# Earlier first-block keys and queries in the attention prologue: five staging slots, a one-lot lookahead in the weight split, and reordered prologue steps on three engines

A Trainium2 kernel in raw Bass, reviewed for correctness before it was run.

## The reference

~~~python
import numpy as np
import jax
import jax.numpy as jnp
def _softmax(x, axis=-1):
    return jax.nn.softmax(x, axis=axis)
def _gelu(x):
    return jax.nn.gelu(x, approximate=True)
def _silu(x):
    return jax.nn.silu(x)
def _sigmoid(x):
    return jax.nn.sigmoid(x)
def _layernorm(x, axis=-1, eps=1e-05):
    m = jnp.mean(x, axis=axis, keepdims=True)
    v = jnp.var(x, axis=axis, keepdims=True)
    return (x - m) / jnp.sqrt(v + eps)
def _scatter_add(tgt, idx, src, axis=0):
    return tgt.at[idx].add(src)
def _segment_sum(src, seg, n):
    return jax.ops.segment_sum(src, seg, n)
kernel_name = 'mk_xattn_ffn_d1_seqx_r4_7472c3'
def setup_inputs(seed: int=0):
    np.random.seed(seed)
    _w = jnp.asarray
    def _rec_inputs():
        import jax
        import jax.numpy as jnp
        _rk = jax.random.key(seed)
        x = -0.0003929 + 0.9999 * jax.random.normal(jax.random.fold_in(_rk, 1), (64, 128, 512), jnp.float32)
        _lenS = 128 - jax.random.randint(jax.random.fold_in(_rk, 7), (64,), 0, max(1, 128 // 4) + 1, jnp.int32)
        _lenS2 = 128 - jax.random.randint(jax.random.fold_in(_rk, 8), (64,), 0, max(1, 128 // 4) + 1, jnp.int32)
        _ctx_2048P = jax.random.normal(jax.random.fold_in(_rk, 11), (64, 16, 512), jnp.float32)
        _ctx_2048c = jax.random.dirichlet(jax.random.fold_in(_rk, 511), 0.3 * jnp.ones((16,), jnp.float32), (64, 128))
        _ctx_2048t = jnp.einsum('bsk,bkd->bsd', _ctx_2048c, _ctx_2048P)
        _ctx_2048t = _ctx_2048t * jax.lax.rsqrt(jnp.mean(jnp.square(_ctx_2048t)) + 1e-12) * 0.953939
        ctx_2048 = 4.13588e-05 + 0.999923 * (_ctx_2048t + 0.3 * jax.random.normal(jax.random.fold_in(_rk, 611), (64, 128, 512), jnp.float32))
        return (x, ctx_2048)
    x, ctx_2048 = _rec_inputs()
    def _L0_xattn_setup():
        import jax, jax.numpy as jnp
        import numpy as np
        HIDDEN = 512
        N_HEADS = 16
        N_KV_HEADS = 4
        HEAD_DIM = 128
        EPS = 1e-06
        def rms_norm(x, w, eps=EPS):
            xf = x.astype(jnp.float32)
            var = jnp.mean(xf * xf, axis=-1, keepdims=True)
            return w * (xf * jax.lax.rsqrt(var + eps)).astype(x.dtype)
        key = jax.random.key(seed)
        ks = jax.random.split(key, 8)
        B, S, S_ENC = (4, 512, 256)
        inner = N_HEADS * HEAD_DIM
        kv_dim = N_KV_HEADS * HEAD_DIM
        s = 0.02
        return {'hidden_states': jax.random.normal(ks[0], (B, S, HIDDEN), jnp.float32), 'encoder_hidden_states': jax.random.normal(ks[1], (B, S_ENC, HIDDEN), jnp.float32), 'Wq': jax.random.normal(ks[2], (HIDDEN, inner), jnp.float32) * s, 'Wk': jax.random.normal(ks[3], (HIDDEN, kv_dim), jnp.float32) * s, 'Wv': jax.random.normal(ks[4], (HIDDEN, kv_dim), jnp.float32) * s, 'Wo': jax.random.normal(ks[5], (inner, HIDDEN), jnp.float32) * s, 'q_norm_w': jnp.ones((HEAD_DIM,), jnp.float32), 'k_norm_w': jnp.ones((HEAD_DIM,), jnp.float32)}
    _L0_xattn_all = _L0_xattn_setup()
    _L0_xattn_in = {k: v for k, v in _L0_xattn_all.items() if k in ('Wq', 'Wk', 'Wv', 'Wo', 'q_norm_w', 'k_norm_w')}
    del _L0_xattn_all
    def _L0_ffn_setup():
        import jax, jax.numpy as jnp
        import numpy as np
        import math
        NUM_EXPERTS = 12
        TOP_K = 2
        CAP_FACTOR = 1.25
        key = jax.random.key(seed)
        k0, k1, k2, k3, k4 = jax.random.split(key, 5)
        B, S, H, F = (4, 1024, 512, 64)
        hidden_states = jax.random.normal(k0, (B, S, H), jnp.float32)
        gate_w = jax.random.normal(k1, (NUM_EXPERTS, H), jnp.float32) * 0.02
        w1 = jax.random.normal(k2, (NUM_EXPERTS, F, H), jnp.float32) * 0.02
        w2 = jax.random.normal(k3, (NUM_EXPERTS, H, F), jnp.float32) * 0.02
        w3 = jax.random.normal(k4, (NUM_EXPERTS, F, H), jnp.float32) * 0.02
        return dict(hidden_states=hidden_states, gate_w=gate_w, w1=w1, w2=w2, w3=w3)
    _L0_ffn_all = _L0_ffn_setup()
    _L0_ffn_in = {k: v for k, v in _L0_ffn_all.items() if k in ('gate_w', 'w1', 'w2', 'w3')}
    del _L0_ffn_all
    return {'x': x, 'ctx_2048': ctx_2048, 'L0_xattn_Wq': _L0_xattn_in['Wq'], 'L0_xattn_Wk': _L0_xattn_in['Wk'], 'L0_xattn_Wv': _L0_xattn_in['Wv'], 'L0_xattn_Wo': _L0_xattn_in['Wo'], 'L0_xattn_q_norm_w': _L0_xattn_in['q_norm_w'], 'L0_xattn_k_norm_w': _L0_xattn_in['k_norm_w'], 'L0_ffn_gate_w': _L0_ffn_in['gate_w'], 'L0_ffn_w1': _L0_ffn_in['w1'], 'L0_ffn_w2': _L0_ffn_in['w2'], 'L0_ffn_w3': _L0_ffn_in['w3']}
def reference(x, ctx_2048, L0_xattn_Wq, L0_xattn_Wk, L0_xattn_Wv, L0_xattn_Wo, L0_xattn_q_norm_w, L0_xattn_k_norm_w, L0_ffn_gate_w, L0_ffn_w1, L0_ffn_w2, L0_ffn_w3):
    import jax
    import jax.numpy as jnp
    def _L0_xattn_ref(hidden_states, encoder_hidden_states, Wq, Wk, Wv, Wo, q_norm_w, k_norm_w):
        import jax, jax.numpy as jnp
        import numpy as np
        HIDDEN = 512
        N_HEADS = 16
        N_KV_HEADS = 4
        HEAD_DIM = 128
        EPS = 1e-06
        def rms_norm(x, w, eps=EPS):
            xf = x.astype(jnp.float32)
            var = jnp.mean(xf * xf, axis=-1, keepdims=True)
            return w * (xf * jax.lax.rsqrt(var + eps)).astype(x.dtype)
        B, S, _ = hidden_states.shape
        S_enc = encoder_hidden_states.shape[1]
        groups = N_HEADS // N_KV_HEADS
        scale = 1.0 / HEAD_DIM ** 0.5
        q = (hidden_states @ Wq).reshape(B, S, N_HEADS, HEAD_DIM)
        k = (encoder_hidden_states @ Wk).reshape(B, S_enc, N_KV_HEADS, HEAD_DIM)
        v = (encoder_hidden_states @ Wv).reshape(B, S_enc, N_KV_HEADS, HEAD_DIM)
        q = rms_norm(q, q_norm_w)
        k = rms_norm(k, k_norm_w)
        k = jnp.repeat(k, groups, axis=2)
        v = jnp.repeat(v, groups, axis=2)
        scores = jnp.einsum('bqhd,bkhd->bhqk', q, k) * scale
        probs = jax.nn.softmax(scores, axis=-1)
        out = jnp.einsum('bhqk,bkhd->bqhd', probs, v)
        out = out.reshape(B, S, N_HEADS * HEAD_DIM)
        return out @ Wo
    def _L0_ffn_ref(hidden_states, gate_w, w1, w2, w3):
        import jax, jax.numpy as jnp
        import numpy as np
        import math
        NUM_EXPERTS = 12
        TOP_K = 2
        CAP_FACTOR = 1.25
        B, S, H = hidden_states.shape
        T = B * S
        E = gate_w.shape[0]
        cap = math.ceil(T / E * CAP_FACTOR)
        x = hidden_states.reshape(T, H)
        logits = x @ gate_w.T
        probs = jax.nn.softmax(logits, axis=-1)
        rw, sel = jax.lax.top_k(probs, TOP_K)
        rw = rw / rw.sum(axis=-1, keepdims=True)
        ar_cap = jnp.arange(cap)
        ar_flat = jnp.arange(TOP_K * T, dtype=jnp.int32)
        def per_expert(e, we1, we2, we3):
            mask = sel.T == e
            fm = mask.ravel()
            pos = jnp.cumsum(fm) - 1
            slot_idx = jnp.where(fm & (pos < cap), pos, cap)
            buf = jnp.zeros(cap + 1, jnp.int32).at[slot_idx].set(ar_flat)
            flat = buf[:cap]
            valid = ar_cap < fm.sum()
            tok = flat % T
            slot = flat // T
            xs = x[tok]
            h = jax.nn.silu(xs @ we1.T * (xs @ we3.T)) @ we2.T
            w = jnp.where(valid, rw[tok, slot], 0.0)
            return (tok, h * w[:, None])
        toks, contribs = jax.vmap(per_expert)(jnp.arange(E), w1, w2, w3)
        out = jnp.zeros((T, H), x.dtype).at[toks.ravel()].add(contribs.reshape(-1, H))
        return out.reshape(B, S, H)
    x = x + _L0_xattn_ref(_layernorm(x, axis=-1), ctx_2048, L0_xattn_Wq, L0_xattn_Wk, L0_xattn_Wv, L0_xattn_Wo, L0_xattn_q_norm_w, L0_xattn_k_norm_w)
    x = x + _L0_ffn_ref(_layernorm(x, axis=-1), L0_ffn_gate_w, L0_ffn_w1, L0_ffn_w2, L0_ffn_w3)
    return x
_drawn_inputs = setup_inputs
def setup_inputs(seed=0):
    import zlib
    import numpy as np
    out = dict(_drawn_inputs(seed))
    spreads = {'L0_xattn_q_norm_w': (1.0, 0.6), 'L0_xattn_k_norm_w': (1.0, 0.6)}
    factors = {'L0_ffn_gate_w': 6.026, 'L0_ffn_w1': 5.738, 'L0_ffn_w2': 5.652, 'L0_ffn_w3': 5.732}
    for name, (base, spread) in spreads.items():
        noise = np.random.default_rng([zlib.crc32(name.encode()), seed]).standard_normal(out[name].shape)
        drawn = base * np.exp(spread * noise) if base else spread * noise
        out[name] = jnp.asarray(drawn.astype(out[name].dtype))
    for name, factor in factors.items():
        out[name] = (out[name] * factor).astype(out[name].dtype)
    return out
~~~

## The kernel before

This version passed the check below.

Parts that the change does not touch are left out, as marked.

~~~python
from contextlib import ExitStack
import numpy as np
import concourse.bass as bass
from concourse import mybir
from concourse.alu_op_type import AluOpType as ALU
NB, SEQ, HID = 64, 128, 512
NH, NG, HD = 16, 4, 128
HPG = NH // NG
NC = HID // 128
NU = NB * NG
T = NB * SEQ
E, F = 12, 64
CAP = -(-T * 5 // (4 * E))
NT = -(-CAP // 128)
CP = NT * 128
STRIDE = 2 * CP
LIST1 = E * STRIDE
SPARE = LIST1 + E * CP
BIG = 1 << 20
ATTN_EPS, LN_EPS = 1e-6, 1e-5
LOWEST = float(np.finfo(np.float32).min)
def experts(nc, gt, w13, w2T, out):
    f32, i32 = mybir.dt.float32, mybir.dt.int32
    ACT = mybir.ActivationFunctionType
    wait, wait_apart, sem, pb, ident, ones_b, macc, xn2_d, table_d = (gt[k] for k in (
        "wait", "wait_apart", "sem", "pb", "ident", "ones_b", "macc", "xn2_d", "table_d"))
    with ExitStack() as ctx:
        def sb(name, shape, dt=f32):
            return ctx.enter_context(nc.sbuf_tensor(name, shape, dt))
        tot, first_n = sb("tot", [128, E]), sb("first_n", [128, E], i32)
        w13_s = [sb(f"w13_{i}", [128, NC, 2 * F]) for i in range(2)]
        w2_s = [sb(f"w2_{i}", [F, HID]) for i in range(2)]
        from_i = [sb(f"from_{i}", [128, NT, 2], i32) for i in range(2)]
        to_i = [sb(f"to_{i}", [128, NT, 2], i32) for i in range(2)]
        xg = [sb(f"xg_{i}", [128, NT, HID]) for i in range(2)]
        xgT = sb("xgT", [128, NC, CP])
        h3, g13, eg, hT = (sb(nm, [F, CP]) for nm in ("h3", "g13", "eg", "hT"))
        yb = [sb(f"yb_{i}", [128, NT, HID]) for i in range(2)]
        T_B, H_B, Y_B = [pb[0], pb[1], pb[6], pb[7]], pb[2:4], pb[4:6]
# ... lines 40 to 57 left out
        HALF = [(0, 512), (512, CP)]
        CNT = [(NT + 1) // 2, NT // 2]
        PAIRS = E // 2
# ... lines 61 to 67 left out
        def _(sp):
# ... lines 69 to 95 left out
            sp.dma_start(table_d[0:E * STRIDE, :].rearrange("(e s) o -> e s o", e=E)[:, CAP:CP, :],
                         table_d[SPARE + CAP:SPARE + CP, :][None, :, :].broadcast_to([E, CP - CAP, 2])
                         ).then_inc(d_tail, 16)
            sp.wait_ge(d_tail, 16)
# ... lines 100 to 115 left out
        def _(pool):
            def gather(j, i):
                wait_apart(pool, (d_from[i], 16 * j + 16), (xg_used[i], j))
                for t in range(NT):
                    nc.gpsimd.indirect_dma_start(
                        out=xg[i][:, t, :], out_offset=None, in_=xn2_d,
                        in_offset=bass.IndirectOffsetOnAxis(ap=from_i[i][:, t, 0:1], axis=0),
                        bounds_check=T - 1, oob_is_err=False).then_inc(d_g[i], 16)
            def scatter_add(j, i):
                e = 2 * j + i
                wait_apart(pool, (d_to[i], 16 * j + 16), (d_add[1 - i], 16 * NT * (j + i)))
                for t in range(NT):
                    wait_apart(pool, (yev_done[t % 2], CNT[t % 2] * e + t // 2 + 1))
                    nc.gpsimd.indirect_dma_start(
                        out=out, out_offset=bass.IndirectOffsetOnAxis(ap=to_i[i][:, t, 0:1], axis=0),
                        in_=yb[i][:, t, :], in_offset=None, compute_op=ALU.add).then_inc(d_add[i], 16)
            for i in range(2):
                nc.gpsimd.memset(xg[i][:, :, :], 0.0).then_inc(s_z, 1)
# ... lines 134 to 149 left out
        def _(pe):
            def transposes(j, i):
                e = 2 * j + i
                pe.wait_ge(d_g[i], 16 * NT * (j + 1))
                for t in range(NT):
                    wait(pe, ev_done, NT * e + max(0, t - 3))
                    for c in range(NC):
                        tr = nc.tensor.transpose(T_B[t % 4][:, c * 128:(c + 1) * 128],
                                                 xg[i][:, t, c * 128:(c + 1) * 128], ident[:, :])
                    tr.then_inc(tr_done, 1)
            def up(j, i):
# ... lines 161 to 164 left out
                pe.wait_ge(ev_done, NT * (e + 1))
                for k, (lo, hi) in enumerate(HALF):
                    wait(pe, g_done, 2 * e)
                    for c in range(NC):
                        mm = nc.tensor.matmul(H_B[k][:, 0:hi - lo], w13_s[i][:, c, :], xgT[:, c, lo:hi],
                                              start=(c == 0), stop=(c == NC - 1))
                    mm.then_inc(h_done, 1)
            def down(j, i):
# ... lines 173 to 197 left out
        def weigh_outputs(eng, scaled, p, j, i):
            e = 2 * j + i
            wait(eng, d_to[i], 16 * j + 16)
            wait(eng, d_add[i], 16 * NT * j)
            for n, t in enumerate(range(p, NT, 2)):
                eng.wait_ge(y_done[p], CNT[p] * e + n + 1)
                scaled(yb[i][:, t, :], Y_B[p][:, :], to_i[i][:, t, 1:2].bitcast(f32)).then_inc(yev_done[p], 1)
        @block.scalar
        def _(act):
            def first_half(j, i):
                e = 2 * j + i
                wait(act, h_done, 2 * e)
                for t in range(NT):
                    act.wait_ge(tr_done, NT * e + t + 1)
                    nc.scalar.copy(xgT[:, :, t * 128:(t + 1) * 128],
                                   T_B[t % 4][:, :].rearrange("p (c t) -> p c t", c=NC)).then_inc(ev_done, 1)
                wait(act, g_done, 2 * e)
                for k, (lo, hi) in enumerate(HALF):
                    act.wait_ge(h_done, 2 * e + k + 1)
                    nc.scalar.copy(h3[:, lo:hi], H_B[k][F:2 * F, 0:hi - lo]).then_inc(h3_done, 1)
# ... lines 218 to 234 left out
        def _(dve):
            def products(j, i):
                e = 2 * j + i
                wait(dve, hs_done, e)
                for k, (lo, hi) in enumerate(HALF):
                    dve.wait_ge(h3_done, 2 * e + k + 1)
                    nc.vector.tensor_tensor(g13[:, lo:hi], H_B[k][0:F, 0:hi - lo], h3[:, lo:hi],
                                            ALU.mult).then_inc(g_done, 1)
            def silu(j, i):
                e = 2 * j + i
                dve.wait_ge(e_done, e + 1)
                nc.vector.tensor_scalar(eg[:, :], eg[:, :], 1.0, None, ALU.add).then_inc(dn_done, 1)
                dve.wait_ge(dn_done, e + 1)
                nc.vector.reciprocal(eg[:, :], eg[:, :]).then_inc(rc_done, 1)
# ... lines 249 to 251 left out
            def step(j, i, more=True):
                if more:
                    products(j + i, 1 - i)
                weigh_outputs(dve, lambda o, x, w: nc.vector.tensor_scalar(o, x, w, None, ALU.mult), 1, j, i)
                if more:
                    silu(j + i, 1 - i)
            dve.wait_ge(s_tot, 1)
            nc.vector.tensor_scalar(tot[:, :], pb[0][:, 0:E], float(CAP), None, ALU.min).then_inc(s_min, 1)
            dve.wait_ge(s_min, 1)
            nc.vector.tensor_copy(first_n[:, :], tot[:, :]).then_inc(s_n, 1)
# ... lines 262 to 270 left out
def build(nc, x, xT, cT, wq, wk, wv, wo, qw, kw, gateT, w13, w2T, out):
    f32, f32r, bf16, i32, u32 = (mybir.dt.float32, mybir.dt.float32r, mybir.dt.bfloat16,
                                 mybir.dt.int32, mybir.dt.uint32)
    ACT = mybir.ActivationFunctionType
    AX = mybir.AxisListType
    xn2_d = nc.dram_tensor("xn2_scratch", (T, HID), f32, kind="Internal").ap()
    table_d = nc.dram_tensor("token_table", (SPARE + CP, 2), i32, kind="Internal").ap()
# ... lines 278 to 298 left out
    with keep:
        def sem(name):
            return keep.enter_context(nc.semaphore(name))
        def psum(name):
            return keep.enter_context(nc.psum_tensor(name, [128, 512], f32))
        ident = keep.enter_context(nc.sbuf_tensor("ident", [128, 128], f32))
        ones_b = keep.enter_context(nc.sbuf_tensor("ones_b", [128, 128], bf16))
        macc = keep.enter_context(nc.sbuf_tensor("macc", [128, 2 * E], bf16))
        pb = [psum(f"pb{i}") for i in range(8)]
        s_table, s_const = sem("s_table_scattered"), sem("s_const")
        with ExitStack() as ctx:
            def sb(name, shape, dt=f32):
                return ctx.enter_context(nc.sbuf_tensor(name, shape, dt))
            wqp = [sb(f"wq_{p}", [128, NC, NH * HD], f32r) for p in ("hi", "lo")]
            wkvp = [sb(f"wkv_{p}", [128, 2, NC, NG * HD], f32r) for p in ("hi", "lo")]
            wop = [sb(f"wo_{p}", [128, NH, HID], f32r) for p in ("hi", "lo")]
            xp = [sb(f"x_{p}", [128, NC, 128], f32r) for p in ("hi", "lo")]
            cp = [sb(f"c_{p}", [128, NC, 128], f32r) for p in ("hi", "lo")]
            qp = [sb(f"q_{p}", [128, HPG, 128], f32r) for p in ("hi", "lo")]
            k_parts = sb("k_parts", [128, NG, 2, 128], f32r)
# ... lines 319 to 321 left out
            otp = [sb(f"ot_{p}", [128, HPG, 128], f32r) for p in ("hi", "lo")]
            work = sb("work", [128, 8, 512])
            q_nat, probs, k_nat, xn2 = (work[:, i, :] for i in range(4))
            raw, x_stat, x_res = (work[:, i, :] for i in range(4, 7))
            junk = work[:, 7, :].rearrange("p (h t) -> p h t", h=4)
            xn2T = k_nat
            tri = sb("tri", [128, 128], bf16)
            gate = sb("gate", [128, NC, E])
            iota12 = sb("iota12", [128, E])
            mean_w = sb("mean_w", [128, 128])
            sentinel = sb("sentinel", [128, NT, 2], i32)
            small = sb("small", [128, 160])
            at = [0]
            def sm(n, dt=f32):
                v = small[:, at[0]:at[0] + n]
                at[0] += n
                return v if dt is f32 else v.bitcast(dt)
            smax, nmax, psums, rsums = sm(4), sm(4), sm(4), sm(4)
            q_ssq, q_ms, q_rms = sm(4), sm(4), sm(4)
            k_ssq, k_ms, k_rms = sm(4), sm(4), sm(4)
            neghalf = sm(4)
            bn_x, mv_x, eps_x = sm(6), sm(2), sm(1)
            bn_2, mv_2, ve_2, rstd_2 = sm(6), sm(2), sm(1), sm(1)
            wqk, qw_s, kw_s = sm(1), sm(1), sm(1)
            lg, top8, idx8, idxf = sm(E), sm(8), sm(8, u32), sm(2)
            mask = sm(E, bf16)
            posm, pos2, over = sm(2 * E), sm(2), sm(2)
            dst, tokf, entry = sm(2, i32), sm(1), sm(4, i32)
            entry_t = entry.rearrange("p (k o) -> p k o", k=2)
            diff, e10, den = sm(1), sm(1), sm(1)
            list_off = sm(2)
            Q_B, V_B, S0_B, S1_B, PT_B, QT_B, OT_B, WO_B = pb
            d_w = [sem(f"d_w_stage{i}") for i in range(6)]
            d_small, d_c, d_x, d_xs, d_xr = sem("d_small"), sem("d_c"), sem("d_x"), sem("d_xs"), sem("d_xr")
            d_x1, d_xn2, d_sent = sem("d_x1_stored"), sem("d_xn2_stored"), sem("d_sentinel")
            s_mw, s_zero = sem("s_mw"), sem("s_zero")
            df_done, e10_done, den_done, w0_done, w1_done = (sem(n) for n in (
                "diff_done", "exp_diff_done", "den10_done", "w0_done", "w1_done"))
            w_mean, w_cent, w_hi, w_lo = sem("w_mean"), sem("w_centred"), sem("w_hi"), sem("w_lo")
            wqk_done = sem("wqk_done")
            c_hi, c_lo, x_hi, x_lo = sem("c_hi"), sem("c_lo"), sem("x_hi"), sem("x_lo")
            k_done, v_done, q_done = sem("k_done"), sem("v_done"), sem("q_done")
            k_cp, k_sq, k_m, k_r, k_sc, k_tr, k_hi, k_lo = (sem(n) for n in (
                "k_copied", "k_squared", "k_meansq", "k_rms", "k_scaled", "k_transposed", "k_hi", "k_lo"))
            v_hi, v_lo = sem("v_hi"), sem("v_lo")
            q_cp, q_sq, q_m, q_r, q_tr, q_hi, q_lo = (sem(n) for n in (
                "q_copied", "q_squared", "q_meansq", "q_rms", "q_transposed", "q_hi", "q_lo"))
            sc_half, s2_cp = sem("scores_half"), sem("scores_copied")
            sc_done, mx_done, nm_done, exp_done, rs_done, p_done = (sem(n) for n in (
                "scores_done", "max_done", "negmax_done", "exp_done", "rsum_done", "probs_done"))
            pt_done, pt_hi, pt_lo, ot_done, ot_hi, ot_lo = (sem(n) for n in (
                "pt_done", "pt_hi", "pt_lo", "ot_done", "ot_hi", "ot_lo"))
            wo_used, wo_done, x1_done, b2_done, mv2_done, ve2_done, r2_done, xn2_done = (sem(n) for n in (
                "wo_used", "wo_done", "x1_done", "bn2_done", "mv2_done", "ve2_done", "rstd2_done", "xn2_done"))
            bx_done, mvx_done, eps_done = sem("bnx_done"), sem("mvx_done"), sem("eps_done")
            xt_done, xt_cp, lg_done, lg_cp, t8, i8, ixf, mk = (sem(n) for n in (
                "xn2T_done", "xn2T_copied", "logits_done", "logits_copied", "top8_done", "idx8_done",
                "idxf_done", "mask_done"))
            pos_done, pm, p2, ov, ovb, d0, d1, dst_rdy, tok_i, tok_n, mac = (sem(n) for n in (
                "pos_done", "pos_masked", "pos_reduced", "over_done", "over_big", "dst_a", "dst_b",
                "dst_ready", "token_ids", "token_next", "macc_done"))
            block = ctx.enter_context(nc.Block())
            LOTS = ([("k", n) for n in range(NG)] + [("v", n) for n in range(NG)] + [("q", n) for n in range(NH)]
                    + [("o", n) for n in range(NH)])
            NLOT = len(LOTS)
            V_IN, Q_IN = 2 * NG, 2 * NG
            STAGES = (0, 1, 2, 3, 6, 7)
            NST = len(STAGES)
            def stage(l):
                flat = work[:, STAGES[l % NST], :]
                return flat if LOTS[l][0] == "o" else flat.rearrange("p (c n) -> p c n", c=NC)
            def lot_parts(l):
                kind, n = LOTS[l]
                cols = slice(n * 128, (n + 1) * 128)
                if kind in "kv":
                    return [w[:, "kv".index(kind), :, cols] for w in wkvp]
                if kind == "q":
                    return [w[:, :, cols] for w in wqp]
                return [w[:, n, :] for w in wop]
            def lot_landed(eng, l):
                eng.wait_ge(d_w[l % NST], 16 * (l // NST + 1))
            def mean_cols(n):
                return (S0_B, S1_B, PT_B, QT_B)[n % 4][:, 0:128]
            @block.sync
            def _(sp):
                sp.dma_start(gate[:, :, :], gateT).then_inc(d_small, 16)
                sp.dma_start(qw_s, qw).then_inc(d_small, 16)
                sp.dma_start(kw_s, kw).then_inc(d_small, 16)
                raw_v = raw.rearrange("p (c t) -> p c t", c=NC)
                def load_c(b):
                    wait(sp, x_lo, b)
                    sp.dma_start(raw_v, cT[b]).then_inc(d_c, 16)
                def load_x(b):
                    wait(sp, c_lo, b + 1)
                    sp.dma_start(raw_v, xT[b]).then_inc(d_x, 16)
                def load_stat(b):
                    wait(sp, bx_done, b)
                    sp.dma_start(x_stat, x[b]).then_inc(d_xs, 16)
                def load_res(b):
# ... lines 421 to 429 left out
                wq_v = wq.rearrange("(c p) n -> p c n", p=128)
                for l, (kind, n) in enumerate(LOTS):
                    if l == NG:
                        load_c(0)
# ... lines 434 to 438 left out
                    cols = slice(n * 128, (n + 1) * 128)
                    src = (wo[cols, :] if kind == "o" else wq_v[:, :, cols] if kind == "q"
                           else wkv_v["kv".index(kind)][:, :, cols])
                    sp.dma_start(stage(l), src).then_inc(d_w[l % NST], 16)
                sp.wait_ge(s_const, 1)
                sp.dma_start(table_d[LIST1:, :].rearrange("(e p t) o -> p e (t o)", p=128, t=NT),
                             sentinel[:, :, :].rearrange("p t o -> p (t o)")[:, None, :].broadcast_to(
                                 [128, E + 1, 2 * NT])).then_inc(d_sent, 16)
                sp.dma_start(out[T:T + CP, :], x.rearrange("b t n -> (b t) n")[0:CP, :]).then_inc(d_sent, 16)
                sp.wait_ge(w_lo, NLOT)
                load_res(0)
                def body(b, first=False, last=False):
# ... lines 451 to 471 left out
            def _(pe):
                pe.wait_ge(s_mw, 1)
                def mean(n):
                    l = Q_IN + n
                    lot_landed(pe, l)
                    wait(pe, w_cent, n - 3)
                    for c in range(NC):
                        mm = nc.tensor.matmul(mean_cols(n), mean_w[:, :], stage(l)[:, c, :],
                                              start=(c == 0), stop=(c == NC - 1))
                    mm.then_inc(w_mean, 1)
                PARTS = ((0, 0), (0, 1), (1, 0))
                def project(bank, lhs, rhs):
                    n = 0
                    for c in range(NC):
                        for a, b_ in PARTS:
                            mm = nc.tensor.matmul(bank[:, :], lhs[a][:, c, :], rhs[b_][:, c, :],
                                                  start=(n == 0), stop=(n == 3 * NC - 1))
                            n += 1
                    return mm
# ... lines 491 to 498 left out
                def values(b):
# ... lines 500 to 502 left out
                    project(V_B, cp, [w[:, 1, :, :] for w in wkvp]).then_inc(v_done, 1)
                def queries(b, g):
                    weights_in(b, Q_IN + HPG * (g + 1))
                    if g == 0:
# ... lines 507 to 551 left out
                def attend(b, g):
# ... lines 553 to 556 left out
                    if g == 3:
                        wait(pe, pos_read_count, b)
                    for n, (a, b_) in enumerate(PARTS):
                        mm = nc.tensor.matmul(OT_B[:, :], vp[a][:, g, :], ptp[b_][:, :, :],
                                              start=(n == 0), stop=(n == 2))
                    mm.then_inc(ot_done, 1)
                def out_project(b, g, h):
                    u = 4 * b + g
                    weights_in(b, Q_IN + NH + HPG * g + h + 1)
                    if h == 0:
                        wait(pe, ot_lo, u + 1)
                        if g == 0:
                            wait(pe, x1_done, b)
                    for n, (a, b_) in enumerate(PARTS):
                        mm = nc.tensor.matmul(WO_B[:, :], otp[a][:, h, :], wop[b_][:, g * HPG + h, :],
                                              start=(g == 0 and h == 0 and n == 0),
                                              stop=(g == NG - 1 and h == HPG - 1 and n == 2))
                    if h == HPG - 1:
                        mm.then_inc(wo_used, 1)
                def transpose_x(b, last=False):
                    wait(pe, xn2_done, b + 1)
                    if not last:
                        wait(pe, v_lo, b + 2)
                    for c in range(NC):
                        tr = nc.tensor.transpose(V_B[:, c * 128:(c + 1) * 128],
                                                 xn2[:, c * 128:(c + 1) * 128], ident[:, :])
                    tr.then_inc(xt_done, 1)
                def route(b):
                    wait(pe, xt_cp, b + 1)
                    for c in range(NC):
                        mm = nc.tensor.matmul(V_B[:, 0:E], xn2T[:, c * 128:(c + 1) * 128], gate[:, c, :],
                                              start=(c == 0), stop=(c == NC - 1))
                    mm.then_inc(lg_done, 1)
                def positions(b, last=False):
                    wait(pe, mk, b + 1)
                    wait(pe, mac, b + 1)
                    wait(pe, ot_lo, NU if last else 4 * b + 7)
                    nc.tensor.matmul(OT_B[:, 0:2 * E], tri[:, :], mask, start=True, stop=False)
                    nc.tensor.matmul(OT_B[:, 0:2 * E], ones_b[:, :], macc[:, :],
                                     start=False, stop=True).then_inc(pos_done, 1)
                pos_read_count = pm
                for n in range(NH):
                    mean(n)
                    if n == 3:
                        keys(0)
                    if n == 7:
                        values(0)
                pe.wait_ge(s_const, 1)
                pe.wait_ge(d_small, 48)
                queries(0, 0)
                transpose_k(0)
                transpose_q(0, 0)
                def body(b, first=False, last=False):
                    for g in range(NG):
                        has_prev = not (first and g == 0)
                        has_next = not (last and g == NG - 1)
                        prev = (b, g - 1) if g else (b - 1, NG - 1)
                        nxt = (b, g + 1) if g < NG - 1 else (b + 1, 0)
                        scores(b, g)
                        if has_prev:
                            attend(*prev)
                        if g == 3 and not last:
                            keys(b + 1)
                            values(b + 1)
                        if has_next:
                            queries(*nxt)
                        if g == 2 and not first:
                            transpose_x(b - 1)
                        if has_prev:
                            out_project(*prev, 0)
                        if has_prev:
                            out_project(*prev, 1)
                        if g == 3 and not last:
                            transpose_k(b + 1)
                        if has_next:
                            transpose_q(*nxt)
                        transpose_p(b, g)
                        if g == 2 and not first:
                            route(b - 1)
                        if g == 3 and not first:
                            positions(b - 1)
                        if has_prev:
# ... lines 639 to 652 left out
            def _(act):
                raw_v = raw.rearrange("p (c t) -> p c t", c=NC)
                def split_c(b):
                    wait(act, d_c, 16 * (b + 1))
                    wait(act, v_done, b)
                    nc.scalar.copy(cp[0][:, :, :], raw_v).then_inc(c_hi, 1)
                def split_x(b):
                    wait(act, d_x, 16 * (b + 1))
                    wait(act, q_done, 4 * b)
                    nc.scalar.copy(xp[0][:, :, :], raw_v).then_inc(x_hi, 1)
                def copy_k(b):
                    wait(act, k_done, b + 1)
                    wait(act, k_tr, b)
# ... lines 666 to 689 left out
                def copy_s2(b, g):
                    u = 4 * b + g
                    wait(act, pt_done, u)
                    for k, done in enumerate((sc_half, sc_done)):
                        wait(act, done, u + 1)
                        nc.scalar.copy(probs[:, 256 * k:256 * k + 256].rearrange("p (h t) -> p h t", h=2),
# ... lines 696 to 702 left out
                                                  ACT.Exp, bias=nmax[:, h:h + 1], scale=q_rms[:, h:h + 1],
                                                  accum_out=psums[:, h:h + 1])
                    ex.then_inc(exp_done, 1)
                def split_p(b, g):
                    u = 4 * b + g
                    wait(act, pt_done, u + 1)
                    wait(act, ot_done, u)
                    nc.scalar.copy(ptp[0][:, :, :], PT_B[:, :].rearrange("p (h t) -> p h t", h=HPG)).then_inc(pt_hi, 1)
                def split_o(b, g):
                    u = 4 * b + g
                    wait(act, ot_done, u + 1)
                    wait(act, wo_used, u)
                    nc.scalar.copy(otp[0][:, :, :], OT_B[:, :].rearrange("p (h t) -> p h t", h=HPG)).then_inc(ot_hi, 1)
                def exp_diff(b):
                    wait(act, df_done, b + 1)
                    wait(act, w1_done, b)
                    nc.scalar.activation(e10, diff, ACT.Exp).then_inc(e10_done, 1)
                def copy_xt(b, keys_after=True):
                    wait(act, xt_done, b + 1)
                    if keys_after:
                        wait(act, k_tr, b + 2)
                    nc.scalar.copy(xn2T, V_B[:, :]).then_inc(xt_cp, 1)
                for l, (kind, n) in enumerate(LOTS):
                    if kind == "q":
                        act.wait_ge(w_cent, n + 1)
                    else:
                        lot_landed(act, l)
                    nc.scalar.copy(lot_parts(l)[0], stage(l)).then_inc(w_hi, 1)
                    if l == V_IN - 1:
                        split_c(0)
                    if l == Q_IN + 2 * NG - 1:
                        split_x(0)
                act.wait_ge(w_lo, NLOT)
                copy_k(0)
                copy_q(0, 0)
                split_k(0)
                split_q(0, 0)
                def body(b, first=False, last=False):
                    for g in range(NG):
                        prev = (b, g - 1) if g else (b - 1, NG - 1)
                        nxt = (b, g + 1) if g < NG - 1 else (b + 1, 0)
                        copy_s2(b, g)
                        if not (first and g == 0):
                            split_o(*prev)
                        exps(b, g)
                        if g == 3 and not last:
                            split_x(b + 1)
                            copy_k(b + 1)
                        if not (last and g == NG - 1):
                            copy_q(*nxt)
                        if g == 0:
                            split_v(b)
                        if g == 2 and not first:
                            copy_xt(b - 1)
                        if g == 3 and not first:
                            exp_diff(b - 1)
                        if g == 3 and not last:
                            split_k(b + 1)
                        if not (last and g == NG - 1):
                            split_q(*nxt)
                        split_p(b, g)
                        if g == 0 and not last:
                            split_c(b + 1)
                body(0, first=True)
                body(1)
                with act.Fori(2, NB - 1) as b:
# ... lines 769 to 774 left out
            def _(dve):
                def minus(part, whole):
                    return nc.vector.tensor_tensor(part[1], whole, part[0].bitcast(f32), ALU.subtract)
                nc.vector.memset(mean_w[:, :], 1.0 / HID).then_inc(s_mw, 1)
                nc.vector.memset(neghalf, -0.5)
# ... lines 780 to 783 left out
                nc.vector.tensor_tensor(wqk, qw_s, kw_s, ALU.mult).then_inc(wqk_done, 1)
                raw_v = raw.rearrange("p (c t) -> p c t", c=NC)
                def view(bank, n=4):
                    return bank[:, :].rearrange("p (h t) -> p h t", h=n)
# ... lines 788 to 811 left out
                def scale_k(b):
                    wait(dve, k_r, b + 1)
                    kv = k_nat.rearrange("p (g t) -> p g t", g=NG)
                    nc.vector.tensor_tensor(kv, kv, k_rms[:, :, None].broadcast_to([128, NG, 128]),
                                            ALU.mult).then_inc(k_sc, 1)
                def split_k(b):
# ... lines 818 to 855 left out
                def normalise(b, g):
# ... lines 857 to 861 left out
                    pv = probs.rearrange("p (h t) -> p h t", h=HPG)
                    nc.vector.tensor_tensor(pv, pv, rsums[:, :, None].broadcast_to([128, HPG, 128]),
                                            ALU.mult).then_inc(p_done, 1)
                def split_p(b, g):
# ... lines 866 to 890 left out
                def choose(b):
# ... lines 892 to 901 left out
                    nc.vector.tensor_tensor(mask.rearrange("p (k e) -> p k e", k=2),
                                            iota12[:, None, :].broadcast_to([128, 2, E]),
                                            idxf[:, :, None].broadcast_to([128, 2, E]),
                                            ALU.is_equal).then_inc(mk, 1)
                def count(b):
                    wait(dve, pos_done, b + 1)
                    wait(dve, p2, b)
                    nc.vector.tensor_tensor(posm, OT_B[:, 0:2 * E], mask, ALU.mult).then_inc(pm, 1)
                    wait(dve, mac, b + 1)
                    nc.vector.tensor_tensor(macc[:, :], macc[:, :], mask, ALU.add).then_inc(mac, 1)
                def place(b):
                    wait(dve, e10_done, b + 1)
                    nc.vector.tensor_scalar(den, e10, 1.0, None, ALU.add).then_inc(den_done, 1)
                    wait(dve, pm, b + 1)
                    nc.vector.tensor_reduce(pos2, posm.rearrange("p (k e) -> p k e", k=2), AX.X,
                                            ALU.add).then_inc(p2, 1)
                    wait(dve, den_done, b + 1)
                    wait(dve, s_table, 32 * b)
                    nc.vector.reciprocal(entry_t[:, 0, 1:2].bitcast(f32), den).then_inc(w0_done, 1)
                    wait(dve, p2, b + 1)
                    nc.vector.tensor_scalar(over, pos2, float(CAP), float(BIG), ALU.is_ge, ALU.mult).then_inc(ov, 1)
                    wait(dve, w0_done, b + 1)
                    nc.vector.tensor_tensor(entry_t[:, 1, 1:2].bitcast(f32), entry_t[:, 0, 1:2].bitcast(f32), e10,
                                            ALU.mult).then_inc(w1_done, 1)
                    wait(dve, ov, b + 1)
                    nc.vector.tensor_tensor(over, over, pos2, ALU.add).then_inc(ovb, 1)
                    wait(dve, tok_n, b)
                    nc.vector.tensor_copy(entry_t[:, :, 0], tokf.broadcast_to([128, 2])).then_inc(tok_i, 1)
                    wait(dve, ovb, b + 1)
                    nc.vector.scalar_tensor_tensor(out=over[:, 0:1], in0=idxf[:, 0:1], scalar=float(STRIDE),
                                                   in1=over[:, 0:1], op0=ALU.mult, op1=ALU.add)
                    nc.vector.scalar_tensor_tensor(out=over[:, 1:2], in0=idxf[:, 1:2], scalar=float(CP),
                                                   in1=over[:, 1:2], op0=ALU.mult, op1=ALU.add).then_inc(d0, 1)
                    wait(dve, tok_i, b + 1)
                    nc.vector.tensor_scalar(tokf, tokf, 128.0, None, ALU.add).then_inc(tok_n, 1)
                    wait(dve, d0, b + 1)
                    nc.vector.tensor_tensor(dst, over, list_off, ALU.add).then_inc(dst_rdy, 1)
                for l, (kind, n) in enumerate(LOTS):
                    if kind == "q":
                        dve.wait_ge(w_mean, n + 1)
                        nc.vector.tensor_tensor(stage(l), stage(l), mean_cols(n)[:, None, :].broadcast_to([128, NC, 128]),
                                                ALU.subtract).then_inc(w_cent, 1)
                    dve.wait_ge(w_hi, l + 1)
                    hi, lo = lot_parts(l)
                    nc.vector.tensor_tensor(lo, stage(l), hi.bitcast(f32), ALU.subtract).then_inc(w_lo, 1)
                    if l == V_IN - 1:
                        split_c(0)
                    if l == Q_IN + 2 * NG - 1:
                        split_x(0)
                        stats_x(0)
                dve.wait_ge(s_const, 1)
                square_k(0)
                square_q(0, 0)
                scale_k(0)
                split_k(0)
                split_q(0, 0)
                def body(b, first=False, last=False):
                    early = isinstance(b, int) and b < 2
                    for g in range(NG):
                        prev = (b, g - 1) if g else (b - 1, NG - 1)
                        nxt = (b, g + 1) if g < NG - 1 else (b + 1, 0)
                        if g == 3 and not first:
                            copy_logits(b - 1)
                        maxima(b, g)
                        if not (first and g == 0):
                            split_o(*prev)
                        if g == 1 and not first:
                            residual(b - 1)
                        if g == 2 and not first:
                            norm2(b - 1)
                        if g == 3 and not early:
                            place(b - 2)
                        if g == 3 and not first:
# ... lines 975 to 1011 left out
            def _(pool):
# ... lines 1013 to 1037 left out
                def rms_q(b, g):
                    u = 4 * b + g
                    wait(pool, q_sq, u + 1)
                    if g == 0:
                        wait(pool, eps_done, b + 1)
                    nc.gpsimd.tensor_tensor(q_ms, q_ssq, eps_x.broadcast_to([128, HPG]), ALU.add).then_inc(q_m, 1)
                    wait(pool, q_m, u + 1)
                    wait(pool, exp_done, u)
                    nc.gpsimd.tensor_tensor(q_rms, q_ms, neghalf, ALU.pow).then_inc(q_r, 1)
                def rstd2(b):
                    wait(pool, mv2_done, b + 1, apart=True)
                    nc.gpsimd.tensor_scalar(ve_2, mv_2[:, 1:2], LN_EPS, None, ALU.add).then_inc(ve2_done, 1)
                    wait(pool, ve2_done, b + 1)
                    wait(pool, xn2_done, b)
                    nc.gpsimd.tensor_tensor(rstd_2, ve_2, neghalf[:, 0:1], ALU.pow).then_inc(r2_done, 1)
                def scatter(b):
                    wait_apart(pool, (dst_rdy, b + 1), (w1_done, b + 1))
                    for k in range(2):
                        nc.gpsimd.indirect_dma_start(
                            out=table_d, out_offset=bass.IndirectOffsetOnAxis(ap=dst[:, k:k + 1], axis=0),
                            in_=entry_t[:, k, :], in_offset=None, bounds_check=SPARE - 1,
                            oob_is_err=False).then_inc(s_table, 16)
                pool.wait_ge(mac, 1)
# ... lines 1061 to 1089 left out
def kernel(x, ctx_2048, L0_xattn_Wq, L0_xattn_Wk, L0_xattn_Wv, L0_xattn_Wo, L0_xattn_q_norm_w,
# ... lines 1091 to 1093 left out
    def by_width(a):
        a = np.asarray(a)
        return np.ascontiguousarray(a.reshape(NB, SEQ, NC, 128).transpose(0, 3, 2, 1))
    def pieces(a):
        return np.ascontiguousarray(a.reshape(NC, 128, -1).transpose(1, 0, 2))
    w1, w2, w3 = (np.asarray(a) for a in (L0_ffn_w1, L0_ffn_w2, L0_ffn_w3))
    w13 = np.concatenate([w1, w3], axis=1).transpose(0, 2, 1)
    w13 = np.ascontiguousarray(w13.reshape(E, NC, 128, 2 * F).transpose(0, 2, 1, 3))
    arrays = {
        "x": np.ascontiguousarray(x), "xT": by_width(x), "cT": by_width(ctx_2048),
# ... lines 1104 to 1110 left out
    aps = {n: nc.dram_tensor(n, a.shape, mybir.dt.from_np(a.dtype), kind="ExternalInput").ap()
           for n, a in arrays.items()}
    out = nc.dram_tensor("out", (T + CP, HID), mybir.dt.float32, kind="ExternalOutput").ap()
# ... lines 1114 to 1117 left out
~~~

## The change

The prologue streams 40 weight lots through staging slots in `work`, and the first attention block should start before all of them are split. Slot 2 (`k_nat`) leaves the staging ring, so ScalarE can run `copy_k(0)` in the middle of the stream and free the projection bank. TensorE can then issue `queries(0, 0)` straight after the last column mean. VectorE centres lot l+1 before it computes the low part of lot l, so ScalarE's high-part copy of the next query lot no longer waits behind that subtraction.

~~~diff
--- before.py
+++ after.py
@@ -350,9 +350,9 @@
             entry_t = entry.rearrange("p (k o) -> p k o", k=2)
             diff, e10, den = sm(1), sm(1), sm(1)
             list_off = sm(2)
             Q_B, V_B, S0_B, S1_B, PT_B, QT_B, OT_B, WO_B = pb
-            d_w = [sem(f"d_w_stage{i}") for i in range(6)]
+            d_w = [sem(f"d_w_stage{i}") for i in range(5)]
             d_small, d_c, d_x, d_xs, d_xr = sem("d_small"), sem("d_c"), sem("d_x"), sem("d_xs"), sem("d_xr")
             d_x1, d_xn2, d_sent = sem("d_x1_stored"), sem("d_xn2_stored"), sem("d_sentinel")
             s_mw, s_zero = sem("s_mw"), sem("s_zero")
             df_done, e10_done, den_done, w0_done, w1_done = (sem(n) for n in (
@@ -384,9 +384,9 @@
             LOTS = ([("k", n) for n in range(NG)] + [("v", n) for n in range(NG)] + [("q", n) for n in range(NH)]
                     + [("o", n) for n in range(NH)])
             NLOT = len(LOTS)
             V_IN, Q_IN = 2 * NG, 2 * NG
-            STAGES = (0, 1, 2, 3, 6, 7)
+            STAGES = (0, 1, 3, 6, 7)
             NST = len(STAGES)
             def stage(l):
                 flat = work[:, STAGES[l % NST], :]
                 return flat if LOTS[l][0] == "o" else flat.rearrange("p (c n) -> p c n", c=NC)
@@ -600,11 +600,12 @@
                     if n == 3:
                         keys(0)
                     if n == 7:
                         values(0)
+                    if n == NH - 1:
+                        queries(0, 0)
                 pe.wait_ge(s_const, 1)
                 pe.wait_ge(d_small, 48)
-                queries(0, 0)
                 transpose_k(0)
                 transpose_q(0, 0)
                 def body(b, first=False, last=False):
                     for g in range(NG):
@@ -731,10 +732,10 @@
                     if l == V_IN - 1:
                         split_c(0)
                     if l == Q_IN + 2 * NG - 1:
                         split_x(0)
+                        copy_k(0)
                 act.wait_ge(w_lo, NLOT)
-                copy_k(0)
                 copy_q(0, 0)
                 split_k(0)
                 split_q(0, 0)
                 def body(b, first=False, last=False):
@@ -935,12 +936,13 @@
                     wait(dve, tok_i, b + 1)
                     nc.vector.tensor_scalar(tokf, tokf, 128.0, None, ALU.add).then_inc(tok_n, 1)
                     wait(dve, d0, b + 1)
                     nc.vector.tensor_tensor(dst, over, list_off, ALU.add).then_inc(dst_rdy, 1)
-                for l, (kind, n) in enumerate(LOTS):
-                    if kind == "q":
+                for l in range(NLOT):
+                    if l + 1 < NLOT and LOTS[l + 1][0] == "q":
+                        n, part = LOTS[l + 1][1], stage(l + 1)
                         dve.wait_ge(w_mean, n + 1)
-                        nc.vector.tensor_tensor(stage(l), stage(l), mean_cols(n)[:, None, :].broadcast_to([128, NC, 128]),
+                        nc.vector.tensor_tensor(part, part, mean_cols(n)[:, None, :].broadcast_to([128, NC, 128]),
                                                 ALU.subtract).then_inc(w_cent, 1)
                     dve.wait_ge(w_hi, l + 1)
                     hi, lo = lot_parts(l)
                     nc.vector.tensor_tensor(lo, stage(l), hi.bitcast(f32), ALU.subtract).then_inc(w_lo, 1)
~~~

## The check

The check is the build for the chip, then a run in the instruction-level simulator with its race detector on. The run must end, and the outputs must be finite and agree with the reference within bounds. The ways it can end:

A. it passes
B. a data race: two accesses to the same memory (SBUF, PSUM or DRAM) that nothing orders, a PSUM bank conflict among them
C. a semaphore race: a wait that different increments can meet, or an increment or clear that is not ordered with a wait and can change what the wait sees
D. deadlock or hang: instructions wait on each other for ever, whether the build finds the cycle, the simulator stops, or the run times out
E. NaN or inf turns up in an output or on the way
F. wrong values: finite, but they differ from the reference by more than the check allows
G. a read of memory that was never written or still holds another tile's data, or an access out of bounds
H. the build refuses the kernel: no space, an operand or instruction that the hardware rules do not allow, or a check of the builder such as low-precision accumulation
I. the chip stops the program with an error

## The review, before the run

Several bodies are left out (`queries`, `keys`, `square_k`, and SP's lot wait), so some links below are inferred from names and from the steady-state loop.

**Staging ring.** `NST` becomes 5 and `d_w` has five semaphores, so every `l % NST` is in range. Each semaphore carries eight lots, up to 128. If SP's hidden wait uses `NST`, lot l loads once `w_lo` reaches l-4, leaving one DMA outstanding per semaphore. Slot 2 is no longer written by any lot, so the early write of `k_nat` meets no staged data.

**VectorE lookahead.** The centred lots are l+1 = 8 to 23, n = 0 to 15, each once. At iteration l the centring needs lot l+1 landed, hence `w_lo` ≥ l-3, and VectorE has already posted l. `mean(n)` needs `w_cent` ≥ n-3, and n centrings are done by then. The later low part reads centred data only after `w_hi`, and ScalarE took `w_cent` before posting it. The order holds.

**Cycles.**
- `keys(0)`, after `mean(3)`, needs `c_lo`, which VectorE posts at l = 7. That iteration now also needs lot 8 and `mean(0)`, both of which precede `keys(0)`.
- `copy_k(0)`, at ScalarE's l = 15, needs only `k_done`.
- `queries(0, 0)` comes after all 16 means, so VectorE can finish its loop even if TensorE waits there for `k_cp` or `k_sq`.
- SP's `load_x(0)` waits for `c_lo`. Placed before lot 8's DMA it would close a cycle; from l = 9 onward that cycle does not arise. Its position is not shown.

**PSUM.** The means use S0, S1, PT and QT. The keys must have sat in another bank to survive until the old, late `copy_k(0)`, so Q_B is likely. `queries` must already wait for that bank, because the body runs `keys(b + 1)`, `values(b + 1)`, then `queries(*nxt)`. Queries need neither `ident` nor the small weights, so passing the `s_const` and `d_small` waits is harmless.

**Other slots.** `copy_q(0, 0)` still follows `act.wait_ge(w_lo, NLOT)`, which protects slot 0. `load_res(0)` still follows SP's `w_lo` wait. The arithmetic is unchanged, so numerics are not a concern.

**Least trusted place: `junk`, which is `work[:, 7, :]`.** It is the natural scratch output of `square_k` and `square_q`. Slot 7 is still a stage, and 39 % 5 = 4 selects it, so the last lot is now read from slot 7. VectorE reads `stage(39)` in its final subtraction, passes `dve.wait_ge(s_const, 1)`, and enters `square_k(0)`, which presumably writes `junk`.

Formerly `copy_k(0)` came after `act.wait_ge(w_lo, NLOT)`. VectorE's wait on `k_cp` therefore implied that its own 40 low parts were complete. Now `k_cp` is posted near lot 15 and says nothing about lot 39. `s_const` is about constants. `w_hi` ≥ 40 covers ScalarE's read and the DMA, but not VectorE's own read. No semaphore remains between that read and the write of slot 7.

The hazard is write-after-read on one engine. An in-order engine would probably keep the values right, so the question is whether the detector demands a semaphore. The kernel's habits suggest that it does. `wait(dve, tok_i, b + 1)` stands before the `tokf` update solely for such a pair. `wait(dve, p2, b)` guards `posm` in the same way, and `wait(dve, hs_done, e)` appears to do so for `g13`. No visible same-engine pair of this kind is left unguarded. `square_q(0, 0)` remains covered, because `copy_q` still follows the full `w_lo` wait.

The doubt is whether `square_k` really writes `junk`, and whether the detector exempts reads followed by writes on one engine.

Chances: A 0.37, B 0.46, C 0.02, D 0.09, E 0.01, F 0.02, G 0.02, H 0.01, I 0.00.

Forecast: B

## The result

The version failed with a data race.

~~~text
RaceCondition: Single-core race (core 0)
WRITE(work) without proper synchronization with prior op READ(work) which is DVE instruction #66, but this WRITE is only synchronized with DVE instructions through #61.
Prior Instruction I-2147 : DVE TensorTensor wait:S[w_hi]>=40 out=[dt.float32r@wo_lo_set+7680:[[8192, 128], [1, 512]]] in=[dt.float32@work_set+3584:[[4096, 128], [1, 512]], dt.float32@wo_hi_set+7680:[[8192, 128], [1, 512]]] op=AluOpType.subtract  update:S[w_lo]++1
Current Instruction I-2150 : DVE TENSOR_TENSOR_REDUCE wait:S[k_copied]>=1 out=[dt.float32@work_set+3584:[[4096, 128], [1, 128]], dt.float32@small_set+28:[[160, 128], [1, 1]]] in=[dt.float32@work_set+1024:[[4096, 128], [1, 128]], dt.float32@work_set+1024:[[4096, 128], [1, 128]], 0, 1] isa_opcode=174 verify=True op_name=TENSOR_TENSOR_REDUCE rd1_en=True subdim=0 shape=CustomDveShape.TTSS imm2=0.0 row=1 perf_max=0 stateful=False 
~~~

## The repair

A later version passed the same check. Against the failing version:

~~~diff
--- before.py
+++ after.py
@@ -946,18 +946,19 @@
                     dve.wait_ge(w_hi, l + 1)
                     hi, lo = lot_parts(l)
                     nc.vector.tensor_tensor(lo, stage(l), hi.bitcast(f32), ALU.subtract).then_inc(w_lo, 1)
                     if l == V_IN - 1:
                         split_c(0)
                     if l == Q_IN + 2 * NG - 1:
                         split_x(0)
                         stats_x(0)
                 dve.wait_ge(s_const, 1)
+                dve.wait_ge(w_lo, NLOT)
                 square_k(0)
                 square_q(0, 0)
                 scale_k(0)
                 split_k(0)
                 split_q(0, 0)
                 def body(b, first=False, last=False):
                     early = isinstance(b, int) and b < 2
                     for g in range(NG):
                         prev = (b, g - 1) if g else (b - 1, NG - 1)
~~~

## Why

The message names two VectorE instructions that touch slot 7 of `work`. I-2147 reads `work_set+3584`, which is 7 × 512, and writes `wo_lo_set+7680`, which is 15 × 512. It is the low-part subtraction of the last lot, `("o", 15)`, lot 39. The five-slot ring puts that lot in slot 7, because 39 % 5 = 4 and `STAGES = (0, 1, 3, 6, 7)`.

I-2150 writes 128 columns at the same offset, the start of `junk = work[:, 7, :]`. It reads `work_set+1024`, slot 2, which is `k_nat`. Its accumulator goes to `small_set+28`. Counting the `sm` calls gives 16 columns for the softmax statistics and 12 for the `q_` ones, so column 28 is `k_ssq`. This is the square of the keys in `square_k(0)`, whose body is left out. Its wait is `S[k_copied]>=1`.

The order of events is short. VectorE issues the lot 39 subtraction, passes `dve.wait_ge(s_const, 1)` and the `k_copied` wait, and starts the square into `junk`. Nothing VectorE waits on in between says that its own subtraction has finished.

The lost order was transitive. Before the change ScalarE ran `act.wait_ge(w_lo, NLOT)` and then `copy_k(0)`. A `k_copied` of 1 therefore implied 40 increments of `w_lo`, every low part included. The change moved `copy_k(0)` into ScalarE's iteration l = 15. From there `k_copied` cannot imply anything about lot 39.

The message's "through #61" fits what remains. From iteration 23 onward the loop emits one subtraction per lot, so if #66 is lot 39, #61 is lot 34. Lot 34 was the previous user of slot 7. `w_hi>=40` implies that lot 39's DMA landed, and that DMA presumably waited for lot 34's `w_lo`. SP's wait is left out, so this chain is inferred from the numbers.

The ring change decides which lot last occupies slot 7. With six slots lot 39 sat in slot 3, and lot 35 was the last in slot 7. Moving `copy_k(0)` with the old ring would still have left lot 35's read uncovered by the same reasoning, besides exposing slot 2 (not run).

The repair is the one line `dve.wait_ge(w_lo, NLOT)` before `square_k(0)`. Lot 39's subtraction carries the 40th increment of `w_lo`, so the wait passes only when that read is complete. It restores the lost order rather than hiding the report. It adds no cycle, since all 40 increments belong to instructions that stand earlier in VectorE's own program.

The repaired version passed with everything else in the change kept: the five-slot ring, the earlier `copy_k(0)`, the earlier `queries(0, 0)` and the one-lot lookahead in centring. The last two have no part in the fault.

## On a chip

Nothing shown settles harm on a chip. The Trainium skill's VectorE page says that the drain between VectorE operations does not make a read after a write safe, and measures stale results there, but it measures no write overtaking an earlier instruction's read; VectorE's queue issues in strict FIFO order, but nothing shown says whether that alone protects such a read. If it happened, part of the low half of the last `wo` lot would be wrong.

## The review in hindsight

The review forecast B and named the right pair. The deciding step was to ask what the moved signal still proved: "Now `k_cp` is posted near lot 15 and says nothing about lot 39." It paired that with 39 % 5 = 4, which puts the last lot in `work[:, 7, :]`, the same bytes as `junk`.

It also checked the remaining waits one at a time: `s_const` is about constants, and `w_hi` ≥ 40 covers ScalarE and the DMA but not VectorE's own read. The message agrees on both the pair and the gap. Its ring estimate, that lot l loads once `w_lo` reaches l-4, also matches the "through #61" figure.

The body of `square_k` is left out, so its use of `junk` had to be inferred. The review said so and kept 0.37 on a pass. The visible self-waits `wait(dve, tok_i, b + 1)` and `wait(dve, p2, b)` were good evidence that the detector wants a semaphore between a read and a later write on one engine. No real flaw shows in the reasoning about the race.

## What to carry to other kernels

When a producer is moved earlier, list what its semaphore used to imply through the waits that stood before it, and check each consumer that relied on that implication. Include the consumer's own earlier instructions: this race detector asks for a wait or an explicit drain between a read and a later overlapping write even on one engine. When a staging ring shares memory with scratch buffers, recompute which item last occupies each slot after the ring size changes, and find the wait that covers its last reader.
